# A change to a kernel

A Trainium2 kernel in raw Bass. Each change is traced through the code before it is run; then its result is given, and at the end why.

## The inputs

The reference program's inputs, by name, type and shape:

~~~text
L0_attn_x: float32 [8, 512, 128]
L0_attn_P_q: float32 [16, 128, 64]
L0_attn_P_k: float32 [16, 128, 64]
L0_attn_P_v: float32 [16, 128, 64]
L0_attn_P_o: float32 [16, 128, 64]
L0_ffn_Wqkv: float32 [6, 128, 3072]
L0_ffn_q_scale: float32 [6, 64]
L0_ffn_k_scale: float32 [6, 64]
L0_ffn_Wo: float32 [6, 1024, 128]
L0_ffn_ln_g: float32 [6, 128]
L0_ffn_ln_b: float32 [6, 128]
L0_ffn_W1: float32 [6, 128, 682]
L0_ffn_b1: float32 [6, 682]
L0_ffn_W2: float32 [6, 341, 128]
L0_ffn_b2: float32 [6, 128]
~~~

## The kernel

This version passes the check below. Parts that the changes do not touch are left out, as marked.

~~~python
from contextlib import ExitStack
import numpy as np
import concourse.bass as bass
from concourse import mybir
F32 = mybir.dt.float32
F32R = mybir.dt.float32r
BF16 = mybir.dt.bfloat16
ALU = mybir.AluOpType
ACT = mybir.ActivationFunctionType
AX = mybir.AxisListType
NB = 8
T = 512
D = 128
P = 128
MT = T // P
H = 16
DH = 64
DEPTH = 6
NI = DEPTH * NB
WIN = 32
G = 4
HG = H // G
CQ = HG * DH
# ... lines 24 to 27 left out
FCH = [(o, min(P, DI - o)) for o in range(0, DI, P)]
NF = len(FCH)
STEPS = H
NEG = -1e30
LN_EPS = 1e-5
def ge(engine, sem, count):
    if isinstance(count, int) and count <= 0:
        return
    engine.wait_ge(sem, count)
# ... lines 37 to 56 left out
def shifted_loads(sp, x_sh, X, batch, done):
    src, dst = tokens(X, batch).rearrange("p (m d) -> p m d", d=D), x_sh.rearrange("p (m d) -> p m d", d=D)
    half = D // 2
    sp.dma_start(dst[:, :, 0:half], src[:, :, 0:half]).then_inc(done, 16)
    sp.dma_start(dst[1:P, :, half:D], src[0:P - 1, :, half:D]).then_inc(done, 16)
    sp.dma_start(dst[0:1, 1:MT, half:D], src[P - 1:P, 0:MT - 1, half:D]).then_inc(done, 16)
def tokens(X, batch):
    return X[:, batch * T:(batch + 1) * T]
# ... lines 65 to 68 left out
def first_attention(nc, dram, X, ident, banks, w, A, S, X0, kept):
    with ExitStack() as ctx:
        sb = lambda name, shape, dt=F32: ctx.enter_context(nc.sbuf_tensor("f_" + name, shape, dt))
        sem = lambda name: ctx.enter_context(nc.semaphore("f_" + name))
# ... lines 73 to 91 left out
        raw = sb("raw", [P, G, 3 * CQ])
        st, ag = sb("st", [P, MT, 6]), sb("ag", [P, MT, 2])
        ve, rstd, mhalf = sb("ve", [P, MT]), sb("rstd", [P, MT]), sb("mhalf", [P, MT])
# ... lines 95 to 98 left out
        w_hi, w_lo, masks_made = (sem(n) for n in ("w_hi", "w_lo", "masks_made"))
        xh_ready, xl_ready = sem("xh_ready"), sem("xl_ready")
        y_ready, y_out = (sem(n) for n in ("y_ready", "y_out"))
# ... lines 102 to 104 left out
        sum_ready, stats_ready, aggr_ready, var_ready, rstd_ready, x_out = (sem(n) for n in ("sum_ready", "stats_ready", "aggr_ready", "var_ready", "rstd_ready", "x_out"))
        half_set, pad_made = sem("half_set"), sem("pad_made")
# ... lines 107 to 119 left out
        with nc.Block() as block:
            @block.sync
            def _(sp):
                sp.dma_start(xt_sb[:, 0, :], dram["xt"][:, 0:T]).then_inc(xt_loaded[0], 16)
                for dst, src, loaded in ((pw[0][:, :], "pq", wq_loaded), (pw[1][:, :], "pk", wk_loaded), (mask_f[:, :, :], "causal", mask_loaded),
                                         (pick_f[:, :, :], "pick", mask_loaded), (pw[2][:, :], "pv", wv_loaded)):
                    sp.dma_start(dst, dram[src]).then_inc(loaded, 16)
                sp.dma_start(xt_sb[:, 1, :], dram["xt"][:, T:2 * T]).then_inc(xt_loaded[1], 16)
                sp.dma_start(po_sb[:, :, :], dram["po"]).then_inc(wo_loaded, 16)
                sp.dma_start(X[:, :].rearrange("p (n d) -> p n d", d=D), dram["x"]).then_inc(x_loaded, 16)
                for dst, src in w.up_loads(dram, 0) + (w.down_load(dram, 0),) + (
                        (raw[:, :, :], dram["qkv"][0]), (w.scales[:, :, :], dram["scales"][0].partition_broadcast(P)),
                        (w.out[:, :, :], dram["wo"][0]), (A["tabs_c"][:, :, :, :], dram["rot_cos"]),
                        (A["tabs_s"][:, :, :, :], dram["rot_sin"]), (masks_f[:, :, :], dram["windows"])):
                    sp.dma_start(dst, src).then_inc(S["weights"], 16)
                for b in range(2, NB):
                    sp.wait_ge(xl_ready, b - 1)
                    sp.dma_start(xt_sb[:, b % 2, :], dram["xt"][:, b * T:(b + 1) * T]).then_inc(xt_loaded[b % 2], 16)
                for b in range(NB):
                    sp.wait_ge(x_out, b + 1)
                    sp.dma_start(tokens(X0, b), tokens(X, b)).then_inc(kept, 16)
                    if b == 0:
                        sp.wait_ge(pad_made, 1)
                        shifted_loads(sp, A["x_sh"], X, 0, S["x_loaded"])
                for done, count in ((x_loaded, 16), (wo_loaded, 16), (xt_loaded[0], 64), (xt_loaded[1], 64)):
                    sp.wait_ge(done, count)
            @block.tensor
            def _(pe):
                def step(b, j, odd):
# ... lines 149 to 171 left out
                    def projected():
                        if a:
# ... lines 174 to 178 left out
                            part, c = a.pos % 2, slice(a.pos // 2 * P, (a.pos // 2 + 1) * P)
# ... lines 180 to 223 left out
            def _(act):
                def high_w(n):
                    part, c = halves[n]
# ... lines 227 to 236 left out
                def step(b, j, odd):
# ... lines 238 to 241 left out
                    def projected():
                        if a:
                            pair, part = (a.k // 2) % 3, a.pos % 2
# ... lines 245 to 287 left out
            def _(pool):
                pool.memset(mhalf[:, :], -0.5).then_inc(half_set, 1)
                pool.memset(A["x_sh"][0:1, D // 2:D], 0.0).then_inc(pad_made, 1)
                pool.wait_ge(half_set, 1)
                def step(b, j, odd):
# ... lines 293 to 303 left out
                    def power(batch):
                        pool.wait_ge(var_ready, batch + 1)
                        pool.tensor_tensor(rstd[:, :], ve[:, :], mhalf[:, :], ALU.pow).then_inc(rstd_ready, 1)
# ... lines 307 to 312 left out
            def _(dve):
                def low_w(n):
                    part, c = halves[n]
                    dve.wait_ge(w_hi, (0, 2, 1, 3, 4, 5).index(n) + 1)
                    dve.tensor_tensor(wl[part][:, c], pw[part][:, c], wh[part][:, c].bitcast(F32), ALU.subtract).then_inc(w_lo, 1)
# ... lines 318 to 326 left out
                def step(b, j, odd):
# ... lines 328 to 331 left out
                    def maxima(turn):
                        if s:
                            for n, i, tile in tiles(s):
                                if n // 2 == turn:
                                    if n % 2 == 0:
                                        dve.wait_ge(logits_ready, 2 * s.k + turn + 1)
                                    ge(dve, exp_ready, 4 * (s.k - 2) + n + 1)
                                    dve.tensor_reduce(negmax[:, s.par, n:n + 1], p_s[tile % F_BANKS][:, 0:(i + 1) * P],
                                                      AX.X, ALU.max, negate=True).then_inc(max_ready, 1)
# ... lines 341 to 366 left out
                    def add(batch):
# ... lines 368 to 371 left out
                        dve.tensor_tensor(xn[:, :], tokens(X, batch), p_z[:, :], ALU.add).then_inc(sum_ready, 1)
                    def stats(batch):
                        dve.wait_ge(sum_ready, batch + 1)
                        statistics(dve, xn, st, ag, ve, stats_ready, aggr_ready, var_ready, batch)
# ... lines 376 to 396 left out
                    if 3 <= b < 7 and j == 1:
                        dve.wait_ge(S["w_hi"], b - 2)
                        low_weights(dve, A, raw[:, b - 3, :], b - 3).then_inc(S["w_lo"], 1)
# ... lines 400 to 405 left out
def statistics(dve, x, st, ag, ve, stats_ready, aggr_ready, var_ready, n):
    for i in range(MT):
        ins = dve.bn_stats(st[:, i, :], x[:, i * D:(i + 1) * D])
    ins.then_inc(stats_ready, 1)
    dve.wait_ge(stats_ready, n + 1)
    dve.memset(ve[:, :], 0.0)
    for i in range(MT):
        ins = dve.bn_aggr(ag[:, i, :], st[:, i, :])
    ins.then_inc(aggr_ready, 1)
    dve.wait_ge(aggr_ready, n + 1)
    dve.tensor_scalar(ve[:, :], ag[:, :, 1], LN_EPS, None, ALU.add).then_inc(var_ready, 1)
def normalise(dve, x, ag, rstd, rstd_ready, out, done, n):
    dve.wait_ge(rstd_ready, n + 1)
    for i in range(MT):
        ins = dve.tensor_scalar(out[:, i * D:(i + 1) * D], x[:, i * D:(i + 1) * D], ag[:, i, 0:1], rstd[:, i:i + 1],
                                ALU.subtract, ALU.mult)
    ins.then_inc(done, 1)
class Weights:
    def __init__(self, nc, ctx):
        sb = lambda name, shape: ctx.enter_context(nc.sbuf_tensor(name, shape, F32))
        self.scales = sb("w_scales", [P, 2, DH])
        self.out = sb("w_out", [P, 8, D])
        self.w1 = sb("w_w1", [P, 2 * DI])
        self.w2 = sb("w_w2", [P, 2, NF, D])
# ... lines 430 to 434 left out
NP = STEPS // 2
LAG_T, LAG_S, LAG_PT, LAG_O, LAG_Y = 2, 4, 6, 7, 7
P_BIAS, P_NORM, P_TURN, P_GATE, P_GATES, P_GELU, P_VALUES, P_X = 1, 1, 2, 3, 4, 5, 6, 7
# ... lines 438 to 447 left out
def prepared(n):
    if n == 0:
        return 0
    return n // NB + 1 if n % NB == 4 and n // NB + 1 < DEPTH else None
def layer_constants(nc, ctx):
    made = {}
    def sb(name, shape, dt=F32):
        made[name] = ctx.enter_context(nc.sbuf_tensor("a_" + name, shape, dt))
# ... lines 456 to 463 left out
def layer_buffers(nc, ctx, made):
    def sb(name, shape, dt=F32):
        made[name] = ctx.enter_context(nc.sbuf_tensor("a_" + name, shape, dt))
    sb("raw", [P, 2, 3 * CQ])
    sb("minus_half", [P, 4 * HG])
# ... lines 469 to 478 left out
    for n in ("V_even", "V_odd"):
        sb(n, [P, G, MT, CQ])
# ... lines 481 to 484 left out
    sb("PT", [P, 2, 8, P])
    sb("OT", [P, 2, 2, CQ])
    for n in ("w1h", "w1l"):
        sb(n, [P, 2, 2 * DI], F32R)
# ... lines 489 to 497 stand in the diff
    for n in ("gate", "h"):
        sb(n, [P, NF, T])
def layer_pads(nc, ctx, A):
    sem = lambda name: ctx.enter_context(nc.semaphore("c_" + name))
    zeroed, made = sem("zeroed"), sem("made")
    with nc.Block() as block:
        @block.gpsimd
        def _(pool):
            pool.memset(A["minus_half"][:, :], -0.5).then_inc(zeroed, 1)
            pool.memset(A["QK"][:, :, :, 0:WIN], 0.0).then_inc(zeroed, 1)
            pool.memset(A["PN"][:, :, :, :], 0.0).then_inc(zeroed, 1)
            pool.memset(A["h"][:, NF - 1, :], 1.0).then_inc(zeroed, 1)
            pool.wait_ge(zeroed, 4)
        @block.vector
        def _(dve):
            dve.memset(A["V_even"][0:WIN, :, 0, :], 0.0).then_inc(made, 1)
            dve.memset(A["f_sh"][0:1, D // 2:D], 0.0).then_inc(made, 1)
            dve.memset(A["gate"][:, NF - 1, :], 0.0).then_inc(made, 1)
            dve.wait_ge(made, 3)
def high_weights(act, A, raw, g):
    return act.activation(A["wh"][:, g, :], raw, ACT.Copy)
def low_weights(dve, A, raw, g):
    return dve.tensor_tensor(A["wl"][:, g, :], raw, A["wh"][:, g, :].bitcast(F32), ALU.subtract)
def rotation(dve, A, w, m):
    swap = lambda x: x.rearrange("p s (h f) -> p s h f", h=2)
# ... lines 523 to 529 stand in the diff
        A[n] for n in ("x_sh", "xh", "xl", "sq", "ssq", "ssqc", "rn", "u", "v", "r"))
    QK, V_even, V_odd, E, PN, negmax, esum, erec, PT, OT = (
        A[n] for n in ("QK", "V_even", "V_odd", "E", "PN", "negmax", "esum", "erec", "PT", "OT"))
# ... lines 533 to 544 stand in the diff
    def split_at(n, p):
        g = p // 2 - 1 if n % NB == NB - 1 and p in (2, 4, 6) else G - 1 if n % NB == 0 and n and p == 0 else None
        if g is None:
            return None
        last = n if g < G - 1 else n - 1
        layer = last // NB + 1
        return (layer, g, last * NP + 2 * g + 2) if layer < DEPTH else None
    up_column = lambda c, part: slice(DI * (1 - part) + FCH[c][0], DI * (1 - part) + FCH[c][0] + FCH[c][1])
    with nc.Block() as block:
        @block.sync
        def _(sp):
            moved = {}
            def move_values(a):
                name = f"v_moved{a.half}_{a.layer}"
                m = 2 * a.half
                sp.wait_ge(S["v_out"], a.k + 1)
                ge(sp, S[name], moved.get(name, 0))
                sp.dma_start(V_even[WIN:KW, a.g, m:m + 2, :], V_odd[0:64, a.g, m:m + 2, :]).then_inc(S[name], 16)
# ... lines 563 to 585 stand in the diff
                        load_raw(l, 0)
                        load_raw(l, 1)
                        ge(sp, S["rot"], MT * (l - 1))
                        sp.dma_start(w.scales[:, :, :], dram["scales"][l].partition_broadcast(P)).then_inc(S["scales"], 16)
                    if (i, p) in ((NB - 1, 3), (NB - 1, 5)):
                        load_raw(l, (p + 1) // 2)
                    if (i, p) == (2, 3):
                        sp.wait_ge(S["biased"], 2 * l)
                        sp.wait_ge(S["w1_lo"], l)
                        for dst, src in w.up_loads(dram, l):
                            sp.dma_start(dst, src).then_inc(S["w1"], 16)
                    if (i, p) == (3, 3):
                        ge(sp, S["down"], (l - 1) * NB)
                        dst, src = w.down_load(dram, l)
                        sp.dma_start(dst, src).then_inc(S["w2"], 16)
                for g in range(G):
                    back = n * NP + p - (2 * g + 2 + LAG_Y)
                    layer = back // (NB * NP) + 1
                    if back >= 0 and back % (NB * NP) == (NB - 1) * NP and layer < DEPTH:
                        sp.wait_ge(S["y"], back + 2 * g + 2)
                        ge(sp, S["wo"], 16 * (G * (layer - 1) + g))
                        sp.dma_start(w.out[:, 2 * g:2 * g + 2, :], dram["wo"][layer][:, 2 * g:2 * g + 2, :]).then_inc(S["wo"], 16)
# ... lines 608 to 613 stand in the diff
            sp.wait_ge(S["f_loaded"], 48 * NI)
            sp.wait_ge(S["wo"], 16 * G * (DEPTH - 1))
            for name in ("raw0", "raw1", "w1"):
                sp.wait_ge(S[name], 32 * (DEPTH - 1))
            for name in ("scales", "w2"):
                sp.wait_ge(S[name], 16 * (DEPTH - 1))
        @block.tensor
        def _(pe):
            def transpose_x(n):
# ... lines 623 to 626 left out
                for i in range(MT):
                    ins = pe.transpose(p_tb[:, i * P:(i + 1) * P], x_sh[:, i * P:(i + 1) * P], ident[:, :])
                ins.then_inc(S["xt"], 1)
            def turn(n):
                f = n - 2
                if 0 <= f < NI:
                    pe.wait_ge(S["normed"], f + 1)
                    ge(pe, S["h"], NF * f)
                    pe.wait_ge(S["qk_out0"], done(n, P_TURN, LAG_T))
# ... lines 636 to 642 stand in the diff
                    if bank is p_ta:
                        pe.wait_ge(S["qk_out0"], done(n, p, LAG_T))
                    else:
                        pe.wait_ge(S["pt_out1"], done(n, p, LAG_PT))
                    if part == 0:
                        if f % NB == 0 and c == 0:
# ... lines 649 to 659 stand in the diff
                    pe.matmul(bank[0:rows, :], w1h[:, l % 2, col], f_xl[:, :], start=False, stop=True).then_inc(S["up"], 1)
            def down(n):
                f = n - 3
                if 0 <= f < NI:
                    l = f // NB
# ... lines 665 to 672 stand in the diff
                            ins = pe.matmul(p_tb[:, i * P:(i + 1) * P], h[0:rows, c, i * P:(i + 1) * P], w.w2[0:rows, l % 2, c, :],
                                            start=(c + i == 0), stop=(c == NF - 1), skip_group_check=True)
                    ins.then_inc(S["down"], 1)
            def shifts(n):
                l = prepared(n)
                if l is not None:
                    ge(pe, S["w1"], 32 * l)
                    ge(pe, S["pt_out1"], done(n, P_BIAS, LAG_PT))
# ... lines 681 to 685 left out
                    ins.then_inc(S["shift"], 1)
            def project(n, p, mm):
                a = pair_at(n, p, 0)
                if a:
                    if p == 0 and mm == 0:
                        pe.wait_ge(S["xl"], n + 1)
                    if a.first and a.half == 0 and mm == 0:
                        pe.wait_ge(S["w_lo"], G * a.layer + a.g + 1)
# ... lines 694 to 711 left out
            def transpose_qk(n, p, mm):
                t = pair_at(n, p, LAG_T)
                if t:
                    f = n - 2
                    pe.wait_ge(S[f"r{mm}"], t.k + 1)
                    ge(pe, S[f"pt_out{mm}"], done(n, p - (mm == 0), LAG_PT))
                    if n == 0:
                        ge(pe, S[f"qk_out{mm}"], t.k)
                    if mm == 1:
                        if p in (P_GATE, P_GATES):
                            ge(pe, S["gate"], NF * f + 1 + (p == P_GATES) if f >= 0 else 0)
                        if p == P_VALUES:
# ... lines 724 to 730 stand in the diff
                    ins.then_inc(S[f"qkt{mm}"], 1)
            def transpose_probs(n, p, hp):
                t = pair_at(n, p, LAG_PT)
                if t:
                    f = n - 2
                    pe.wait_ge(S[f"pn{hp}"], t.k + 1)
# ... lines 737 to 745 stand in the diff
                            ge(pe, S["gate"], NF * (f + 1))
                        if p == P_VALUES:
# ... lines 748 to 754 stand in the diff
                        ins = pe.transpose(p_t[hp][:, i * P:(i + 1) * P], PN[:, t.par, 2 * hp + i // 2, first:first + P], ident[:, :])
                    ins.then_inc(S[f"pt{hp}"], 1)
            def outputs(n, p):
                a, o = pair_at(n, p, 0), pair_at(n, p, LAG_O)
                if o:
                    group = o.group - o.layer * NB * G
                    pe.wait_ge(S["pt_out0"], o.k + 1)
                    pe.wait_ge(S["pt_out1"], o.k + 1)
                    pe.wait_ge(S[f"v_moved{o.half}_{o.layer}"], (group + 1) * 32)
                    if o.half:
                        pe.wait_ge(S[f"v_moved0_{o.layer}"], (group + 1) * 32)
                    pe.wait_ge(S["v_out"], a.k if a else NI * NP)
# ... lines 767 to 776 left out
            def logits(n, p):
                s = pair_at(n, p, LAG_S)
                if s:
                    pe.wait_ge(S["qk_out0"], s.k + 1)
                    pe.wait_ge(S["qk_out1"], s.k + 1)
# ... lines 782 to 799 left out
            def output_projection(n, p):
                y = pair_at(n, p, LAG_Y)
                if y:
# ... lines 803 to 807 left out
                    for mm in range(2):
                        i = 2 * y.half + mm
                        for hp in range(2):
                            ins = pe.matmul(p_y[:, i * P:(i + 1) * P], OT[:, y.par, hp, mm * P:(mm + 1) * P],
                                            w.out[:, 2 * y.g + hp, :], start=(y.pos + hp == 0 and i == 0),
                                            stop=(y.g == G - 1 and hp == 1), skip_group_check=True)
                    ins.then_inc(S["y"], 1)
            def cycle(n, p):
                project(n, p, 0)
                transpose_probs(n, p, 1)
                outputs(n, p)
                logits(n, p)
# ... lines 820 to 850 stand in the diff
                act.wait_ge(S["xt"], n + 1)
                ge(act, S["v"], (n - 1) * NP)
                act.activation(xh[:, n % 2, :], p_tb[:, :], ACT.Copy).then_inc(S["xh"], 1)
            def turned(n):
                f = n - 2
                if 0 <= f < NI:
                    act.wait_ge(S["turned"], f + 1)
                    ge(act, S["up"], 2 * NF * f)
                    act.activation(f_xh[:, :], p_ta[:, :], ACT.Copy).then_inc(S["f_xh"], 1)
            def gate_out(n, c, bank):
                f = n - 2
                if 0 <= f < NI:
                    rows = FCH[c][1]
                    act.wait_ge(S["up"], 2 * NF * f + c + 1)
                    ge(act, S["h"], NF * (f - 1) + c + 1)
                    if c == 0 and f % NB == 0:
                        act.wait_ge(S["biased"], 2 * (f // NB + 1))
                    act.activation(gate[0:rows, c, :], bank[0:rows, :], ACT.Identity,
                                   bias=bias[0:rows, f // NB % 2, 2 * c:2 * c + 1]).then_inc(S["gate"], 1)
            def gelu(n):
                f = n - 2
                if 0 <= f < NI:
                    act.wait_ge(S["gate"], NF * (f + 1))
                    act.activation(gate[:, :, :], gate[:, :, :], ACT.Gelu).then_inc(S["gelu"], 1)
            def split_up(n):
                l = prepared(n)
                if l is not None:
                    ge(act, S["w1"], 32 * l)
                    ge(act, S["up"], 2 * NF * NB * (l - 1))
                    act.activation(w1h[:, l % 2, :], w.w1[:, :], ACT.Copy, scale=w.cols[:, 0:1]).then_inc(S["w1_hi"], 1)
            def split_qkv(n, p):
                split = split_at(n, p)
                if split:
                    layer, g, count = split
                    act.wait_ge(S["v"], count)
                    act.wait_ge(S[f"raw{g % 2}"], 16 * (2 * (layer - 1) + g // 2 + 1))
                    high_weights(act, A, raw[:, g % 2, :], g).then_inc(S["w_hi"], 1)
# ... lines 888 to 922 left out
            def exps(n, p, hp, turn):
                s = pair_at(n, p, LAG_S)
                if s:
                    act.wait_ge(S["max"], s.k + 1)
                    ge(act, S[f"pn{hp}"], s.k - 1)
                    for i in (2 * turn, 2 * turn + 1):
# ... lines 929 to 931 left out
                    if turn:
                        ins.then_inc(S[f"exp{hp}"], 1)
            def cycle(n, p):
                probs(n, p, 1)
# ... lines 936 to 967 stand in the diff
                a = pair_at(n, p, 0)
                if a:
                    pool.wait_ge(S["red"], a.k + 1)
                    ge(pool, S["r0"], a.k - 1)
                    pool.tensor_tensor(rn[:, a.par, :], ssqc[:, a.par, :], minus_half[:, :], ALU.pow).then_inc(S["rn"], 1)
# ... lines 973 to 993 left out
                                       ALU.mult).then_inc(S[f"r{mm}"], 1)
            def cycle(n, p):
                power(n, p)
                probs(n, p, 0)
# ... lines 998 to 1008 stand in the diff
                dve.wait_ge(S["xh"], n + 1)
                dve.tensor_tensor(xl[:, n % 2, :], p_tb[:, :], xh[:, n % 2, :].bitcast(F32), ALU.subtract).then_inc(S["xl"], 1)
            def turned(n):
                f = n - 2
                if 0 <= f < NI:
                    dve.wait_ge(S["f_xh"], f + 1)
                    ge(dve, S["up"], 2 * NF * f)
                    dve.tensor_tensor(f_xl[:, :], p_ta[:, :], f_xh[:, :].bitcast(F32), ALU.subtract).then_inc(S["f_xl"], 1)
            def product(n, c, bank):
                f = n - 2
                if 0 <= f < NI:
                    rows = FCH[c][1]
                    dve.wait_ge(S["up"], 2 * NF * f + NF + c + 1)
                    dve.wait_ge(S["gelu"], f + 1)
                    ge(dve, S["down"], f)
                    dve.scalar_tensor_tensor(h[0:rows, c, :], bank[0:rows, :], bias[0:rows, f // NB % 2, 2 * c + 1:2 * c + 2],
                                             gate[0:rows, c, :], ALU.add, ALU.mult).then_inc(S["h"], 1)
            def feed_forward_out(n):
                f = n - 3
                if 0 <= f < NI:
                    dve.wait_ge(S["down"], f + 1)
                    out = tokens(X, f % NB)
                    dve.tensor_tensor(out, out, p_tb[:, :], ALU.add).then_inc(S["f_out"], 1)
            def stats(n):
                f = n - 2
                if 0 <= f < NI:
                    dve.wait_ge(S["f_loaded"], 48 * (f + 1))
                    statistics(dve, f_sh, st, ag, ve, S["stats"], S["aggr"], S["var"], f)
            def norm(n):
                f = n - 2
                if 0 <= f < NI:
                    ge(dve, S["turned"], f)
                    normalise(dve, f_sh, ag, rstd, S["rstd"], f_xn[:, :], S["normed"], f)
            def split_up(n):
                l = prepared(n)
                if l is not None:
                    dve.wait_ge(S["w1_hi"], l + 1)
                    dve.scalar_tensor_tensor(w1l[:, l % 2, :], w.w1[:, :], w.cols[:, 0:1], w1h[:, l % 2, :].bitcast(F32), ALU.mult,
                                             ALU.subtract).then_inc(S["w1_lo"], 1)
            def biases(n):
                l = prepared(n)
                if l is not None:
                    dve.wait_ge(S["shift"], l + 1)
                    for rows, cols in ((P, slice(0, 2 * NF - 2)), (FCH[-1][1], slice(2 * NF - 2, 2 * NF))):
                        dve.tensor_tensor(bias[0:rows, l % 2, cols], w.cols[0:rows, 2 + cols.start:2 + cols.stop], p_tb[0:rows, cols],
                                          ALU.add).then_inc(S["biased"], 1)
            def split_qkv(n, p):
                split = split_at(n, p)
                if split:
                    layer, g, count = split
                    dve.wait_ge(S["w_hi"], G * layer + g + 1)
                    low_weights(dve, A, raw[:, g % 2, :], g).then_inc(S["w_lo"], 1)
# ... lines 1061 to 1088 left out
            def add(n, p):
                a = pair_at(n, p, 0)
                if a:
                    dve.wait_ge(S["u_rot"], 2 * a.k + 2)
                    dve.wait_ge(S["v_rot1"], a.k + 1)
                    dve.tensor_tensor(u[:, a.par, :], u[:, a.par, :], v[:, :], ALU.add).then_inc(S["u"], 1)
                    if n % NB == NB - 1 and a.layer + 1 < DEPTH and a.g == G - 1:
                        dve.wait_ge(S["scales"], 16 * (a.layer + 1))
                        for mm in range(2):
                            rotation(dve, A, w, 2 * a.half + mm).then_inc(S["rot"], 1)
            def norms(n, p):
                a = pair_at(n, p, 0)
                if a:
# ... lines 1102 to 1104 left out
                    dve.tensor_reduce(ssq[:, a.par, :], sq[:, :].rearrange("p (h f) -> p h f", f=DH), AX.X,
                                      ALU.add).then_inc(S["summed"], 1)
# ... lines 1107 to 1119 left out
            def residual(n):
                b = n - 1
                if 0 <= b < NI:
                    dve.wait_ge(S["y"], (b + 1) * NP)
                    if b == 0:
# ... lines 1125 to 1148 stand in the diff
                clamp(n, p)
                sines(n, p, 1)
                if p == P_NORM:
                    norm(n)
# ... lines 1153 to 1207 stand in the diff
        ident = ctx.enter_context(nc.sbuf_tensor("ident", [P, P], F32))
        psum = ctx.enter_context(nc.psum_tensor("bank", [P, 8, 512], F32))
        banks = [psum[:, i, :] for i in range(8)]
        X0 = nc.dram_tensor("x0_kept", (P, NB * T), F32).ap()
        ident_loaded = ctx.enter_context(nc.semaphore("ident_loaded"))
        with nc.Block() as block:
            @block.sync
            def _(sp):
                sp.dma_start(ident[:, :], dram["ident"]).then_inc(ident_loaded, 16)
                sp.wait_ge(ident_loaded, 16)
        with ExitStack() as inner:
            w = Weights(nc, inner)
            A = layer_constants(nc, inner)
            S = semaphores(nc, inner, "a_", LAYER_SEMS)
            kept = inner.enter_context(nc.semaphore("kept"))
# ... lines 1223 to 1230 stand in the diff
    seen = (q <= k) & (k <= q + WIN)
    windows = np.stack([np.concatenate([seen & (k >= WIN)] + [seen] * 3, 1), np.concatenate([seen] * 4, 1)], 1)
    half = np.arange(0, DH, 2, dtype=f)
    inv = f(1) / f(10000.0) ** (half / f(DH))
    t = np.arange(T, dtype=f)
    freqs = np.concatenate([t[:, None] * inv[None]] * 2, 1)
    base = (half + f(0.4 * DH)) / f(1.4 * DH)
    scale = base[None] ** ((t - f(T // 2)) / f(WIN // 2))[:, None]
# ... lines 1239 to 1251 left out
def kernel(**inputs):
# ... lines 1253 to 1257 left out
    wo = x[f + "Wo"].reshape(DEPTH, 8, P, D).transpose(0, 2, 1, 3)
    scales = np.stack([x[f + "q_scale"], x[f + "k_scale"]], 1)
    w2 = np.zeros((DEPTH, NF * P, D), np.float32)
# ... lines 1261 to 1279 left out
    dram = {n[3:]: nc.dram_tensor(n, a.shape, F32, kind="ExternalInput").ap() for n, a in arrays.items()}
# ... lines 1281 to 1285 left out
~~~

## The check

Each version is built for the chip and then run in the instruction-level simulator with its race detector on. The run must end, and the outputs must be finite and agree with the reference within bounds. A version can fail by a data race, a semaphore race, a deadlock, NaN or inf, wrong values, a read of memory that it has not written, or a refusal by the build. The simulator fills memory that was never written with NaN and refuses most reads of bytes that still belong to an earlier tile.

## Change 1, to the kernel above

~~~diff
--- before.py
+++ after.py
@@ -489,9 +489,11 @@
     sb("bias", [P, 2, 2 * NF])
     for n in ("f_sh", "f_xn"):
         sb(n, [P, T])
-    sb("st", [P, MT, 6])
-    sb("ag", [P, MT, 2])
-    for n in ("ve", "rstd"):
+    for n in ("st", "z_st"):
+        sb(n, [P, MT, 6])
+    for n in ("ag", "z_ag"):
+        sb(n, [P, MT, 2])
+    for n in ("ve", "rstd", "z_ve", "z_rstd"):
         sb(n, [P, MT])
     for n in ("f_xh", "f_xl"):
         sb(n, [P, T], F32R)
@@ -523,7 +525,7 @@
     dve.tensor_tensor(A["rot_c"][:, m, :, :], A["tabs_c"][:, m, :, :], w.scales[:, :, :], ALU.mult)
     return dve.tensor_tensor(swap(A["rot_s"][:, m, :, :]), swap(A["tabs_s"][:, m, :, :]), swap(w.scales[:, :, :])[:, :, ::-1, :],
                              ALU.mult)
-def all_layers(nc, X, ident, psum, banks, A, w, dram, S, kept):
+def all_layers(nc, X, X0, out, ident, psum, banks, A, w, dram, S, kept):
     raw, wh, wl, rot_c, rot_s, masks, ident_b, minus_half = (
         A[n] for n in ("raw", "wh", "wl", "rot_c", "rot_s", "masks", "ident_b", "minus_half"))
     x_sh, xh, xl, sq, ssq, ssqc, rn, u, v, r = (
@@ -533,12 +535,13 @@
     w1h, w1l, bias, f_sh, f_xn, f_xh, f_xl, gate, h = (
         A[n] for n in ("w1h", "w1l", "bias", "f_sh", "f_xn", "f_xh", "f_xl", "gate", "h"))
     st, ag, ve, rstd = (A[n] for n in ("st", "ag", "ve", "rstd"))
+    z_st, z_ag, z_ve, z_rstd = (A[n] for n in ("z_st", "z_ag", "z_ve", "z_rstd"))
     p_qk, p_vo, p_ta, p_tb, p_y = banks[0:2], banks[2], banks[5], banks[6], banks[7]
     p_t = (p_ta, p_tb)
     p_s = psum[:, 3:5, 0:4 * KW]
     def every_iteration(engine, cycle):
-        for n in range(NI + 3):
-            for p in range(NP):
+        for n in range(NI + 1):
+            for p in range(NP if n < NI else LAG_Y):
                 cycle(n, p)
     def done(n, p, lag):
         return max(0, min(n * NP + p - lag + 1, NI * NP))
@@ -563,23 +566,39 @@
                 later = slice(m + 1, min(m + 3, MT))
                 sp.dma_start(V_even[0:WIN, a.g, later, :], V_odd[KW:P, a.g, later.start - 1:later.stop - 1, :]).then_inc(S[name], 16)
                 moved[name] = moved.get(name, 0) + 32
+            def shift(b):
+                sp.wait_ge(S["x_out"], b + 1)
+                ge(sp, S["normed"], b)
+                shifted_loads(sp, f_sh, X, b % NB, S["f_loaded"])
+            def load_x0(b):
+                sp.wait_ge(S["w_lo"], G * DEPTH)
+                sp.wait_ge(kept, 16 * NB)
+                ge(sp, S[f"stored{b % 2}"], 16 * (b // 2))
+                sp.dma_start(raw[:, b % 2, 0:T], tokens(X0, b)).then_inc(S[f"x0_loaded{b % 2}"], 16)
+            def store(b):
+                sp.wait_ge(S["z_out"], b + 1)
+                ge(sp, S[f"stored{b % 2}"], 16 * (b // 2))
+                sp.dma_start(out[:, b * MT:(b + 1) * MT, :],
+                             raw[:, b % 2, 0:T].rearrange("p (n d) -> p n d", d=D)).then_inc(S[f"stored{b % 2}"], 16)
             def load_raw(layer, g):
                 sp.wait_ge(S["w_lo"], G * layer + max(0, g - 1))
                 ge(sp, S[f"raw{g % 2}"], 16 * (2 * (layer - 1) + g // 2))
                 sp.dma_start(raw[:, g % 2, :], dram["qkv"][layer][:, g, :]).then_inc(S[f"raw{g % 2}"], 16)
             def cycle(n, p):
+                if p == P_X and n:
+                    shift(n - 1)
                 a = pair_at(n, p, 0)
                 if a:
                     move_values(a)
-                f = n - 2
-                if p == 0 and 0 <= f < NI:
-                    sp.wait_ge(S["x_out"], f + 1)
-                    ge(sp, S["normed"], f)
-                    shifted_loads(sp, f_sh, X, f % NB, S["f_loaded"])
                 if p == 1 and 1 <= n < NI - 1:
                     sp.wait_ge(S["xt"], n + 1)
                     ge(sp, S["f_out"], n + 2 - NB)
                     shifted_loads(sp, x_sh, X, (n + 1) % NB, S["x_loaded"])
+                if n >= NI - 4:
+                    if p == 1:
+                        load_x0(n - NI + 4)
+                    if p == 4:
+                        store(n - NI + 4)
                 l, i = n // NB + 1, n % NB
                 if l < DEPTH:
                     if (i, p) == (1, 2):
@@ -608,6 +627,15 @@
             sp.wait_ge(S["xt"], 1)
             shifted_loads(sp, x_sh, X, 1, S["x_loaded"])
             every_iteration(sp, cycle)
+            shift(NI - 1)
+            load_x0(5)
+            store(5)
+            load_x0(6)
+            load_x0(7)
+            store(6)
+            store(7)
+            for name in ("stored0", "stored1", "x0_loaded0", "x0_loaded1"):
+                sp.wait_ge(S[name], 16 * NB // 2)
             for name, count in moved.items():
                 sp.wait_ge(S[name], count)
             sp.wait_ge(S["x_loaded"], 48 * NI)
@@ -636,7 +664,7 @@
                     for i in range(MT):
                         ins = pe.transpose(p_ta[:, i * P:(i + 1) * P], f_xn[:, i * P:(i + 1) * P], ident[:, :])
                     ins.then_inc(S["turned"], 1)
-            def up(n, p, c, part, bank):
+            def up(n, p, c, part, bank, tail=False):
                 f = n - 2
                 if 0 <= f < NI:
                     l = f // NB
@@ -649,11 +677,13 @@
                             pe.wait_ge(S["w1_lo"], l + 1)
                         pe.wait_ge(S["f_xl"], f + 1)
                         ge(pe, S["xl"], min(n, NI))
-                        ge(pe, S["gate"], NF * f + c)
+                        ge(pe, S["gate"], NF * f + (c // 2 if tail else c))
+                        if tail:
+                            pe.wait_ge(S["f_out"], f)
                     else:
                         pe.wait_ge(S["gate"], NF * (f + 1))
                         ge(pe, S["f_out"], f)
-                        ge(pe, S["h"], NF * f + c)
+                        ge(pe, S["h"], NF * f + (c // 2 if tail else c))
                     col, rows = up_column(c, part), FCH[c][1]
                     pe.matmul(bank[0:rows, :], w1h[:, l % 2, col], f_xh[:, :], start=True, stop=False)
                     pe.matmul(bank[0:rows, :], w1l[:, l % 2, col], f_xh[:, :], start=False, stop=False)
@@ -665,8 +695,8 @@
                     if f % NB == 0:
                         ge(pe, S["w2"], 16 * l)
                     pe.wait_ge(S["h"], NF * (f + 1))
-                    pe.wait_ge(S["qk_out1"], done(n, P_GELU, LAG_T))
-                    ge(pe, S["gate"], NF * min(f + 2, NI))
+                    pe.wait_ge(S["qk_out1"], done(n, P_GELU if n < NI else 0, LAG_T))
+                    ge(pe, S["gate"], NF * (f + 2 if n < NI else f + 1))
                     for c in range(NF):
                         rows = FCH[c][1] + (c == NF - 1)
                         for i in range(MT):
@@ -724,7 +754,7 @@
                             ge(pe, S["h"], NF * f + 1 if f >= 0 else 0)
                         if p == P_X and n + 1 < NI:
                             pe.wait_ge(S["xl"], n + 2)
-                        if p == P_BIAS and prepared(n) is not None:
+                        if p == P_BIAS and n < NI and prepared(n) is not None:
                             pe.wait_ge(S["biased"], 2 * prepared(n) + 2)
                     for c in range(4):
                         ins = pe.transpose(p_t[mm][:, c * P:(c + 1) * P], r[:, t.par, mm * 512 + c * P:mm * 512 + (c + 1) * P], ident[:, :])
@@ -737,9 +767,9 @@
                     pe.wait_ge(S[f"qk_out{hp}"], done(n, p - hp, LAG_T))
                     if n == NI:
                         pe.wait_ge(S[f"pt_out{hp}"], t.k)
-                        if hp == 1 and p > P_GATE:
-                            pe.wait_ge(S["gate"], NF * f + p - P_GATE)
-                    if hp == 0:
+                        if hp == 1 and p == 1:
+                            pe.wait_ge(S["f_out"], f)
+                    if hp == 0 and n < NI:
                         if p == P_TURN:
                             ge(pe, S["f_xl"], f + 1)
                         if p == P_GATES:
@@ -748,7 +778,7 @@
                             ge(pe, S["h"], NF * f + 2 if f >= 0 else 0)
                         if p == P_X:
                             ge(pe, S["h"], NF * (f + 1))
-                    if hp == 1 and p == P_GELU + 1:
+                    if hp == 1 and p == P_GELU + 1 and n < NI:
                         ge(pe, S["f_out"], f)
                     for i in range(4):
                         first = KW if i % 2 else 0
@@ -820,31 +850,40 @@
                 transpose_qk(n, p, 0)
                 if p == P_BIAS:
                     shifts(n)
-                if p == P_GATE:
+                if p == P_GATE and n < NI:
                     up(n, p, 0, 0, p_tb)
                 if p == P_X and n + 1 < NI:
                     transpose_x(n + 1)
                 project(n, p, 1)
-                if p == P_TURN:
+                if p == P_TURN and n < NI:
                     turn(n)
-                if p == P_GATES:
+                if p == P_GATES and n < NI:
                     up(n, p, 1, 0, p_tb)
-                if p == P_VALUES:
+                if p == P_VALUES and n < NI:
                     up(n, p, 0, 1, p_tb)
                 if p == P_X:
                     up(n, p, 2, 1, p_ta)
                 values(n, p)
-                if p == P_GATES:
+                if p == P_GATES and n < NI:
                     up(n, p, 2, 0, p_ta)
-                if p == P_VALUES:
+                if p == P_VALUES and n < NI:
                     up(n, p, 1, 1, p_ta)
                 transpose_qk(n, p, 1)
                 output_projection(n, p)
                 transpose_probs(n, p, 0)
-                if p == P_GELU:
+                if p == (P_GELU if n < NI else 0):
                     down(n)
+            def last_feed_forward(f):
+                n = f + 2
+                turn(n)
+                for part in range(2):
+                    for c in range(NF):
+                        up(n, P_X, c, part, p_t[1 - c % 2], tail=True)
+                down(n + 1)
             transpose_x(0)
             every_iteration(pe, cycle)
+            last_feed_forward(NI - 2)
+            last_feed_forward(NI - 1)
         @block.scalar
         def _(act):
             def high_x(n):
@@ -936,32 +975,40 @@
                 outputs(n, p)
                 squares(n, p, 0)
                 queries_and_keys(n, p, 0)
-                if p == P_GATE:
+                if p == P_GATE and n < NI:
                     gate_out(n, 0, p_tb)
                 if p == P_X and n + 1 < NI:
                     high_x(n + 1)
                 squares(n, p, 1)
-                if p == P_TURN:
+                if p == P_TURN and n < NI:
                     turned(n)
-                if p == P_GATES:
+                if p == P_GATES and n < NI:
                     gate_out(n, 1, p_tb)
                 exps(n, p, 0, 0)
                 exps(n, p, 0, 1)
-                if p == P_GATES:
+                if p == P_GATES and n < NI:
                     gate_out(n, 2, p_ta)
                 queries_and_keys(n, p, 1)
                 values(n, p)
                 probs(n, p, 0)
                 exps(n, p, 1, 0)
                 exps(n, p, 1, 1)
-                if p == P_GELU:
+                if p == P_GELU and n < NI:
                     gelu(n)
-                if p == 0:
+                if p == 0 and n < NI:
                     split_up(n)
                 split_qkv(n, p)
+            def last_feed_forward(f):
+                n = f + 2
+                turned(n)
+                for c in range(NF):
+                    gate_out(n, c, p_t[1 - c % 2])
+                gelu(n)
             act.activation(A["first_exp"][:, :], minus_half[:, 0:1], ACT.Exp)
             high_x(0)
             every_iteration(act, cycle)
+            last_feed_forward(NI - 2)
+            last_feed_forward(NI - 1)
         @block.gpsimd
         def _(pool):
             def power(n, p):
@@ -998,11 +1045,21 @@
                 probs(n, p, 1)
                 units(n, p, 1)
                 units(n, p, 0)
-                f = n - 2
-                if p == 0 and 0 <= f < NI:
-                    pool.wait_ge(S["var"], f + 1)
-                    pool.tensor_tensor(rstd[:, :], ve[:, :], minus_half[:, 0:MT], ALU.pow).then_inc(S["rstd"], 1)
+                if p == 0 and n >= 2:
+                    deviation(n - 2)
+                if p == 2 and n >= NI - 4:
+                    last_deviation(n - NI + 4)
+            def deviation(f):
+                pool.wait_ge(S["var"], f + 1)
+                pool.tensor_tensor(rstd[:, :], ve[:, :], minus_half[:, 0:MT], ALU.pow).then_inc(S["rstd"], 1)
+            def last_deviation(b):
+                pool.wait_ge(S["z_var"], b + 1)
+                pool.tensor_tensor(z_rstd[:, :], z_ve[:, :], minus_half[:, 0:MT], ALU.pow).then_inc(S["z_rstd"], 1)
             every_iteration(pool, cycle)
+            last_deviation(5)
+            deviation(NI - 1)
+            last_deviation(6)
+            last_deviation(7)
         @block.vector
         def _(dve):
             def low_x(n):
@@ -1125,24 +1182,32 @@
                         dve.wait_ge(kept, 16 * NB)
                     out = tokens(X, b % NB)
                     dve.tensor_tensor(out, out, p_y[:, :], ALU.add).then_inc(S["x_out"], 1)
+            def last_stats(b):
+                dve.wait_ge(S[f"x0_loaded{b % 2}"], 16 * (b // 2 + 1))
+                dve.wait_ge(S["f_out"], NI - NB + b + 1)
+                dve.tensor_tensor(tokens(X, b), tokens(X, b), raw[:, b % 2, 0:T], ALU.add).then_inc(S["z_sum"], 1)
+                dve.wait_ge(S["z_sum"], b + 1)
+                statistics(dve, tokens(X, b), z_st, z_ag, z_ve, S["z_stats"], S["z_aggr"], S["z_var"], b)
+            def last_norm(b):
+                normalise(dve, tokens(X, b), z_ag, z_rstd, S["z_rstd"], raw[:, b % 2, 0:T], S["z_out"], b)
             def cycle(n, p):
                 if p == P_X:
                     residual(n)
                 maxima(n, p)
-                if p == P_VALUES:
+                if p == P_VALUES and n < NI:
                     product(n, 0, p_tb)
                 if p == P_X and n + 1 < NI:
                     low_x(n + 1)
                 cosines(n, p, 0)
-                if p == P_TURN:
+                if p == P_TURN and n < NI:
                     turned(n)
-                if p == P_VALUES:
+                if p == P_VALUES and n < NI:
                     product(n, 1, p_ta)
                 if p == P_X:
                     product(n, 2, p_ta)
                 sines(n, p, 0)
                 norms(n, p)
-                if p == P_BIAS:
+                if p == P_BIAS and n < NI:
                     split_up(n)
                     biases(n)
                 cosines(n, p, 1)
@@ -1153,55 +1218,40 @@
                 reciprocals(n, p, 0)
                 if p == 0:
                     stats(n)
-                if p == P_GELU:
+                if p == (P_GELU if n < NI else 0):
                     feed_forward_out(n)
+                if p == 3 and n >= NI - 4:
+                    last_norm(n - NI + 4)
                 reciprocals(n, p, 1)
                 add(n, p)
+                if p == 2 and n >= NI - 4:
+                    last_stats(n - NI + 4)
                 split_qkv(n, p)
             low_x(0)
             every_iteration(dve, cycle)
+            residual(NI)
+            turned(NI)
+            last_stats(5)
+            last_norm(5)
+            for c in range(NF):
+                product(NI, c, p_t[1 - c % 2])
+            stats(NI + 1)
+            norm(NI + 1)
+            feed_forward_out(NI + 1)
+            last_stats(6)
+            turned(NI + 1)
+            last_norm(6)
+            for c in range(NF):
+                product(NI + 1, c, p_t[1 - c % 2])
+            feed_forward_out(NI + 2)
+            last_stats(7)
+            last_norm(7)
 LAYER_SEMS = ("xt xh xl x_loaded f_loaded qk_out0 qk_out1 pt0 pt1 pt_out0 pt_out1 v_out o_out o y pn0 pn1 exp0 exp1 logits r0 r1 "
               "qkt0 qkt1 sq0 sq1 qk v max red u u_rot rec0 rec1 rn v_rot0 v_rot1 summed x_out weights w_hi w_lo raw0 raw1 scales "
-              "wo w1 w2 w1_hi w1_lo shift biased rot normed turned f_xh f_xl up gate gelu h down f_out var rstd stats "
+              "x0_loaded0 x0_loaded1 stored0 stored1 z_sum z_stats z_aggr z_var z_rstd z_out wo w1 w2 w1_hi w1_lo shift biased rot normed turned f_xh f_xl up gate gelu h down f_out var rstd stats "
               "aggr").split() + [f"v_moved{i}_{layer}" for i in range(2) for layer in range(DEPTH)]
 def semaphores(nc, ctx, prefix, names):
     return {n: ctx.enter_context(nc.semaphore(prefix + n)) for n in names}
-def last_norm(nc, X, X0, out):
-    with ExitStack() as ctx:
-        sb = lambda name, shape: ctx.enter_context(nc.sbuf_tensor("n_" + name, shape, F32))
-        sem = lambda name: ctx.enter_context(nc.semaphore("n_" + name))
-        y, x0 = sb("y", [P, NB, T]), sb("x0", [P, NB, T])
-        x0_loaded, sum_ready = sem("x0_loaded"), sem("sum_ready")
-        st, ag = sb("st", [P, NB, MT, 6]), sb("ag", [P, NB, MT, 2])
-        ve, rstd, minus_half = sb("ve", [P, NB, MT]), sb("rstd", [P, NB, MT]), sb("minus_half", [P, MT])
-        stats_ready, aggr_ready, var_ready, rstd_ready, y_ready, half_set, stored = (
-            sem(n) for n in ("stats_ready", "aggr_ready", "var_ready", "rstd_ready", "y_ready", "half_set", "stored"))
-        with nc.Block() as block:
-            @block.vector
-            def _(dve):
-                for b in range(NB + 1):
-                    if b < NB:
-                        dve.wait_ge(x0_loaded, 16)
-                        dve.tensor_tensor(X[:, b * T:(b + 1) * T], X[:, b * T:(b + 1) * T], x0[:, b, :],
-                                          ALU.add).then_inc(sum_ready, 1)
-                        dve.wait_ge(sum_ready, b + 1)
-                        statistics(dve, X[:, b * T:(b + 1) * T], st[:, b], ag[:, b], ve[:, b], stats_ready, aggr_ready, var_ready, b)
-                    if b:
-                        normalise(dve, X[:, (b - 1) * T:b * T], ag[:, b - 1], rstd[:, b - 1], rstd_ready, y[:, b - 1, :], y_ready, b - 1)
-            @block.gpsimd
-            def _(pool):
-                pool.memset(minus_half[:, :], -0.5).then_inc(half_set, 1)
-                pool.wait_ge(half_set, 1)
-                for b in range(NB):
-                    pool.wait_ge(var_ready, b + 1)
-                    pool.tensor_tensor(rstd[:, b, :], ve[:, b, :], minus_half[:, :], ALU.pow).then_inc(rstd_ready, 1)
-            @block.sync
-            def _(sp):
-                sp.dma_start(x0[:, :, :], X0.rearrange("p (b t) -> p b t", b=NB)).then_inc(x0_loaded, 16)
-                for b in range(NB):
-                    sp.wait_ge(y_ready, b + 1)
-                    sp.dma_start(out[:, b * MT:(b + 1) * MT, :], y[:, b, :].rearrange("p (n d) -> p n d", d=D)).then_inc(stored, 16)
-                sp.wait_ge(stored, 16 * NB)
 def build(nc, dram, out):
     with ExitStack() as ctx:
         X = ctx.enter_context(nc.sbuf_tensor("X", [P, NB * T], F32))
@@ -1223,8 +1273,7 @@
             first_attention(nc, dram, X, ident, banks, w, A, S, X0, kept)
             layer_buffers(nc, inner, A)
             layer_pads(nc, inner, A)
-            all_layers(nc, X, ident, psum, banks, A, w, dram, S, kept)
-        last_norm(nc, X, X0, out)
+            all_layers(nc, X, X0, out, ident, psum, banks, A, w, dram, S, kept)
 def tables():
     f = np.float32
     q, k = np.arange(P)[:, None] % 64, np.arange(KW)[None]
~~~

### Trace

1. Hunks in order.
 - Buffers: adds `z_st`, `z_ag`, `z_ve`, `z_rstd`.
 - `all_layers` gains `X0`, `out`; the loop becomes `range(NI + 1)`, with p < `LAG_Y` in the last trip.
 - SP: `shift` moves to `P_X`; `load_x0` and `store` reuse `raw[:, b % 2, 0:T]` with `x0_loaded0/1`, `stored0/1`; a tail follows.
 - PE: `up` gains `tail`; `down` waits change and it moves to p=0 of trip 48; waits on banks `p_ta`/`p_tb` change; `last_feed_forward` is added.
 - ACT: guards and a tail.
 - Pool: `deviation`, `last_deviation`.
 - DVE: `last_stats`, `last_norm`, guards, a tail.
 - Twelve-odd semaphores are added; the separate `last_norm` and its call go.

2. Loop end. NI = 48, NP = 8. Trip 48 runs p = 0..6. The longest lag is 7, and 48*8+6-7 = 383 is the last pair, so no pair is dropped. `P_X` = 7 work of trip 48 is missing: `residual(48)` is called on DVE after the loop, and `up(…,2,1,p_ta)` belongs to the tail. `stats` and `norm` at n=48 still run for f=46, unguarded at p=0 and p=1.

3. Shift. At (n,7) `shift(n-1)` waits `x_out` >= n. `residual(n)` at the head of DVE (n,7) waits `y` >= 8n; PE (n,6) issues pair 8n-1. Does SP stall a move that this needs? The move for pair 8n-1 was issued at (n-1,7), and the one held back, for (n,7), is used by `outputs` at (n+1,6). `normed` >= n-1 comes from DVE (n,1), after the last read of `f_sh`. For n=48, `stats` waits 48*47, met by `shift(46)` at (47,7). The tail's `shift(47)` needs `residual(48)` and `normed` 47, both earlier on DVE than `stats(49)`.

4. Reuse of `raw`. `load_x0` waits `w_lo` >= 24. Four increments come from the first attention; layer 5's come at n=39 (p=2,4,6) and n=40 (p=0). Since `low_weights` waits `w_hi`, ACT's read is finished too. `kept` >= 128 covers every write of X0. Slots: b=0 to 4 at n=44..48. Load 2 waits `stored0` >= 16, load 4 waits 32, load 5 waits `stored1` >= 32, load 6 waits 48, load 7 waits 48; each is the store of b-2. One DMA per semaphore is outstanding, so no mixed increments of two DMAs can meet a wait. Final waits are `16 * NB // 2` = 64: four loads or stores per parity. 512 of 768 columns are used, in bounds.

5. Is X final when `last_stats(b)` adds X0? It waits `f_out` >= 41+b. At (44,2) f_out is 41, from f=40 at (43,5), which is layer 5 batch 0. At (47,2), b=3 needs 44, from f=43 at (46,5). At (48,2), b=4 needs 45, available from (47,5). Tail: 46, 47, 48, with `last_stats(5)` after `feed_forward_out(48)` at (48,0), 6 after f=46, 7 after f=47. The shifted load of the same batch was awaited through `f_loaded` before that f_out, so the rewrite of X follows its readers.

6. Reads and writes inside the final norm. The sum increments `z_sum` and is awaited before `bn_stats`; the Trainium skill warns that consecutive Vector instructions do not make a read-after-write safe, and this wait supplies the order. `z_rstd` is awaited before `normalise`, so the Pool's read of `z_ve` precedes the next memset. `normalise` overwrites `raw` only after `z_sum`, the last reader of X0 there. `z_out` rides the fourth instruction, and the store waits for it. All z buffers are written before their first read.

7. Can the new waits lock? SP (n,1) loads; DVE (n,2) sums after `add`; Pool (n,2) takes the power after its `units`; DVE (n,3) normalises; SP (n,4) stores. Pool's earlier work at (n,2) may need DVE's `add(n,2)`, which stands before `last_stats`. SP held at (n,4) delays only moves from (n,5), which PE needs at (n+1,4). The heads of several Pool and DVE helpers are left out; the printed ones, such as `power` on `r0` >= k-1, look backwards. No cycle appears.

8. `down(48)` at p=0: f=45, h >= 138 from DVE (47,7), gate >= 138, `qk_out1` >= min(383,384) = 383. PE (48,0) has just put pair 382 into `p_tb`, so 383 is exactly its evacuation. The next `p_tb` write is `transpose_probs(48,1,1)`, which waits `f_out` >= 46, the increment of `feed_forward_out(48)`. At p=2..5 only probabilities use the banks, with `pt_out` >= t.k and qk_out waits. Dropping the feed-forward waits there is consistent with the feed-forward work being gone.

9. Tail banks. `p_t[1 - c % 2]` gives p_tb, p_ta, p_tb on all three engines. Is `p_ta` free at `turn(48)`? It waits `qk_out0` 384, with `normed` and `h`, but not `pt_out0`; PE's own `outputs(48,6)` waited `pt_out0` and `pt_out1` >= 384, after the final transposes at (48,5). Part 0: c=0 into p_tb waits f_out >= 46; c=1 into p_ta waits `f_xl` >= 47, after both reads of the turned data; c=2 waits gate >= 138+1, the read of c=0. Part 1: gate >= 141 frees both banks; c=2 waits h >= 139, the product of c=0. `down(49)` waits h >= 141. The second round: `turn(49)` waits h >= 141 and normed 48; c=0 waits f_out >= 47, so `down(49)`'s output has been read. No bank is written while another engine reads it.

10. Tail order by engine. DVE: residual(48), turned(48), sum 5, norm 5, products for f=46, stats/norm for f=47, out f=46, sum 6, turned(49), norm 6, products, out, sum 7, norm 7. Pool: 5, deviation(47), 6, 7, the same sequence. SP: shift(47), load 5, store 5, load 6, load 7, store 6, store 7. `store(5)` needs z_out 6, before DVE waits for f_loaded 48*48, already issued, or load 6. ACT: turned, three gates, gelu, twice; `gate_out` for f=47 needs h up to 3*46+c+1, already done. PE's turn(49) needs norm(49), which needs only turned >= 47. It all drains.

11. Names and legality. `out` is local in `feed_forward_out` and `residual`, so `store` still sees the parameter. New compute operands are SBUF fp32 on DVE and Pool; no Pool operand is PSUM. Growth is 160 bytes a partition; the two 16 KiB buffers of the old block go. Printed layer semaphores come to 90; other lists are left out.

12. No fault was found. The riskiest new access is PE's tail reuse of `p_tb` for c=2, closed by `NF * f + (c // 2 if tail else c)` with the two-bank alternation; second is `raw` as staging, closed by `w_lo` >= 24 and `stored`. Left-out helpers keep some doubt. The forecast is a pass.

Verdict before the run: it passes the check (chance of passing: 86 in 100).

### Result

The version passed the check. It also gave the right result on a Trainium2 chip.

## Why change 1 passed

A near version deadlocked:

~~~text
DeadlockException: Deadlock detected!
simulate(): machine quiescent with 6 timeline(s) still parked — deadlock:
  Core 0: ACT waits for PE, PE waits for ACT.
  Core 0: ACT is stuck at I-69102 (EventSemaphore, just before kernel.py:932): a_pt1 (Sem109) is 379 and must be >= 380. PE I-52559 (Matmult, kernel.py:785) would add 1, but comes 18 instructions after I-52539, where PE is stuck; 4 more instructions would add to it.
  Core 0: PE is stuck at I-52539 (EventSemaphore, just before kernel.py:703): a_qk_out1 (Sem107) is 383 and must be >= 384. ACT I-69120 (Activation, kernel.py:953) would add 1, but comes 13 instructions after I-69102, where ACT is stuck.
[cut]
~~~

From that version to this one:

~~~diff
--- before.py
+++ after.py
@@ -696,5 +696,5 @@
                         ge(pe, S["w2"], 16 * l)
                     pe.wait_ge(S["h"], NF * (f + 1))
-                    pe.wait_ge(S["qk_out1"], done(n, P_GELU, LAG_T))
+                    pe.wait_ge(S["qk_out1"], done(n, P_GELU if n < NI else 0, LAG_T))
                     ge(pe, S["gate"], NF * (f + 2 if n < NI else f + 1))
                     for c in range(NF):
~~~

The easiest place to break is `down(48)`, which this change moves from p = 5 to p = 0. `p_tb` must be empty before PE writes it, so `down` waits on `qk_out1`; the count has to follow the new place.

`done` gives min(48*8 + 0 - 2 + 1, 384) = 383 with `P_GELU if n < NI else 0`. That is the evacuation of pair 382, which `transpose_qk` has just put into `p_tb`. The near version kept p = 5: min(388, 384) = 384, which includes pair 383, transposed only at p = 1.

The message shows the cycle. PE is stuck at I-52539 with `a_qk_out1` at 383, needing 384; by the hunk headers kernel.py:703 is the matmul in `down`, so this is the wait in `down`. The ACT increment I-69120 comes 13 instructions after I-69102, where ACT waits for `a_pt1` >= 380. PE's I-52559, 18 instructions after its stuck wait, would supply that; kernel.py:785 is the transpose in `transpose_probs`, and a count of 380 belongs to pair 379, at p = 1.

The rule comes from the code and the message: on an in-order stream a wait must not need a count whose supplier lies behind that same wait. The next write to `p_tb` is held by `pe.wait_ge(S["f_out"], f)`, with f = 46.

The trace in hindsight. The forecast was right. Step 8 decided it: it worked out 383 and the pair behind it, though as bank reuse, not as the cycle that 384 would make.

False words: step 1, "Twelve-odd semaphores": ten are added. Step 7, "delays only moves": a held store also delays `shift(n - 1)` at (n,7). The printed heads do not all "look backwards" either: `power` also waits `red` >= a.k + 1, a count for the same pair. Step 10, "needs only turned >= 47": `norm(49)` also waits `rstd` >= 48. Step 11, "come to 90": 77 names plus 12 `v_moved` make 89.

Step 7 rested partly on left-out Pool and DVE helpers; the pass settles that no lock arises there in the simulator, and the chip run gave the right result. Step 12 ranked the tail's `p_tb` reuse as riskiest; no run shows that variant failing.

To carry over. When an instruction block is moved to an earlier step of a software pipeline, recompute every wait count derived from its step, and check that the increment it asks for does not depend on work issued behind the wait.
